# A change to a kernel

A Trainium2 kernel in raw Bass. Each change is traced through the code before it is run; then its result is given, and at the end why.

## The inputs

From the reference program:

~~~python
kernel_name = 'mk_gps_d1_gnn_r8_1d7ac7'
~~~

The reference program's inputs, by name, type and shape:

~~~text
x: float32 [6250, 256]
src: int32 [200000]
dst: int32 [200000]
L0_gnn_W: float32 [256, 256]
L0_gnn_att_src: float32 [4, 64]
L0_gnn_att_dst: float32 [4, 64]
L0_gnn_bias: float32 [256]
L0_mix_W_qkv: float32 [256, 384]
L0_mix_W_out: float32 [128, 256]
L0_mix_b_out: float32 [256]
L0_ffn_W_gat: float32 [256, 16]
L0_ffn_att_src: float32 [4, 4]
L0_ffn_att_dst: float32 [4, 4]
L0_ffn_b_gat: float32 [16]
L0_ffn_ln_gamma: float32 [16]
L0_ffn_ln_beta: float32 [16]
L0_ffn_W1: float32 [4, 256, 512]
L0_ffn_b1: float32 [4, 512]
L0_ffn_W2: float32 [4, 512, 256]
L0_ffn_b2: float32 [4, 256]
L0_ffn_edge_index: int32 [2, 131072]
~~~

## The kernel

This version passes the check below. Parts that the changes do not touch are left out, as marked.

~~~python
from contextlib import ExitStack
import concourse.bass as bass
from concourse import mybir
ALU = mybir.AluOpType
ACT = mybir.ActivationFunctionType
F32 = mybir.dt.float32
BF16 = mybir.dt.bfloat16
F32R = mybir.dt.float32r
I32 = mybir.dt.int32
U16 = mybir.dt.uint16
AX_X = mybir.AxisListType.X
RMAX = bass.bass_isa.ReduceOp.max
P = 128
N = 6250
D = 256
NB = 125
BLOCKS = N // NB
# ... lines 18 to 21 left out
GH, GC = 4, 64
EDGES = 200000
EP = 128
GT = 2
CH = 98
CHUNKS = 8
GROUPS = CH * CHUNKS
# ... lines 29 to 34 stand in the diff
STEPS = -(-PAIRS // (PG * SLOTS)) * SLOTS
LISTED = (STEPS + AHEAD) * PG
LH = LISTED // 2
EL = EP * GT
WHOLE_ROWS = EDGES // EL - (CHUNKS - 1) * CH
# ... lines 40 to 43 left out
MH, MD = 4, 32
MW = MH * MD
XH, XE = 4, 4
XF = XH * XE
XROW = XF + XH
XEDGES = 131072
XT = 4
XEP = XEDGES // P
CLASSES = 10
CB = BLOCKS // CLASSES
CN = CB * NB
XSTEPS = XEP // XT + CLASSES - 1
XRING = 5
# ... lines 57 to 61 left out
class Chain:
    def __init__(self, eng, sem, base=0):
        self.eng, self.sem, self.base, self.n = eng, sem, base, 0
    def also(self, ins):
        ins.then_inc(self.sem, 1)
        self.n += 1
    def link(self, ins):
        self.also(ins)
        self.eng.wait_ge(self.sem, self.base + self.n)
TURNS = (slice(0, 3 * P), slice(3 * P, 6 * P), slice(6 * P, 8 * P))
def sort_units():
# ... lines 73 to 75 left out
    rows = [("up", 1 << j) for j in reversed(range(whole))]
    turn = [("turn", n) for n in range(len(TURNS))]
# ... lines 78 to 81 left out
SORT = sort_units()
OPS = {"sign": 1, "mixed": 4, "up": 2, "turn": 1, "ends": 13, "list": 6, "decode": 12}
MOVES = {"mixed": 1, "up": 1}
SORT_DONE = [sum(OPS[kind] for kind, *_ in SORT[:n]) for n in range(len(SORT) + 1)]
SORT_ROOM = [sum(MOVES.get(kind, kind == "turn" and of == [2]) for kind, *of in SORT[:n]) % 2
             for n in range(len(SORT))]
SORT_OPS = SORT_DONE[-1]
# ... lines 89 to 91 left out
    V = nc.vector
# ... lines 93 to 97 left out
    V = nc.vector
    ch.also(V.tensor_tensor(y[:, :, 0, :], x[:, :, 0, :], x[:, :, 1, :], ALU.min))
    ch.also(V.tensor_tensor(y[:, :, 1, :], x[:, :, 0, :], x[:, :, 1, :], ALU.max))
def each_block(eng, step):
    SOME = 6
    trips = (BLOCKS - 4) // SOME
# ... lines 104 to 110 left out
def bcast(ap, axis, n):
    shape = list(ap.shape)
    shape.insert(axis, n)
    return ap.unsqueeze(axis).to_broadcast(shape)
def three_parts(nc, ch, x, parts):
    V = nc.vector
# ... lines 117 to 130 left out
    V = nc.vector
# ... lines 132 to 139 left out
def build(nc, x, src, dst, W, att_src, att_dst, gbias, W_qkv, W_out, b_out, W_gat, xatt_src, xatt_dst, b_gat,
# ... lines 141 to 146 left out
    with ExitStack() as whole:
        def scope(ctx):
            def sb(name, shape, dt=F32):
                return ctx.enter_context(nc.sbuf_tensor(name, shape, dt))
            def ps(name, shape):
                return ctx.enter_context(nc.psum_tensor(name, shape, F32))
            def sem(name):
                return ctx.enter_context(nc.semaphore(name))
            return sb, ps, sem
        sb, _, sem = scope(whole)
# ... lines 157 to 159 left out
        zeros = sb("zeros", [P, ROW])
# ... lines 161 to 175 left out
        with ExitStack() as first:
            fsb, _, _ = scope(first)
# ... lines 178 to 180 left out
            with ExitStack() as inner:
                isb, _, _ = scope(inner)
# ... lines 183 to 186 left out
                step_group, step_block = listed[0:1, 0:LISTED], listed[32:33]
# ... lines 188 to 209 left out
def tables(nc, scope, x, src, dst, W, att_src, att_dst, xedges, table, x_room, ident, ones, zeros, node, agg, sd_all,
# ... lines 211 to 216 left out
    with ExitStack() as ctx:
        sb, ps, _ = scope(ctx)
        def sem(name):
            used.append(nc.alloc_semaphore(name))
            return used[-1]
        rows = sb("rows", [CH, 2, CHUNKS, EL], I32)
# ... lines 223 to 260 left out
        XB = BLOCKS // XCH
# ... lines 262 to 273 left out
        chain = sem("tables_chain")
# ... lines 275 to 287 left out
        def _(sp):
# ... lines 289 to 308 left out
        def _(pool):
            G = nc.gpsimd
            loose = {"allow_small_or_imprecise_dtypes": True}
            G.memset(rows[:, 0, CHUNKS - 1, :], NOWHERE).then_inc(rows_cleared, 1)
            G.memset(rows[:, 1, CHUNKS - 1, :], 0).then_inc(rows_cleared, 1)
# ... lines 314 to 323 left out
            G.memset(zeros[:], 0.0).then_inc(others_set, 1)
            G.iota(node[:], [[1, NB]], base=0, channel_multiplier=0, **loose).then_inc(others_set, 1)
            G.iota(steps[:, 0:XSTEPS], [[1, XSTEPS]], base=0, channel_multiplier=0, **loose).then_inc(others_set, 1)
# ... lines 327 to 329 left out
        def _(dve):
            V = nc.vector
            ch = Chain(dve, chain)
            def measure(c):
                dve.wait_ge(x_loaded[c], 32)
                bs = slice(c * XB, (c + 1) * XB)
                for n in range(c * XB, (c + 1) * XB):
                    ch.also(V.bn_stats(stats[:, n, :], x_room[0:NB, n, :]))
                dve.wait_ge(chain, ch.n)
                mean_and_variance(nc, ch, stats[:, bs, :], mean[:, bs], rstd[:, bs])
                V.tensor_copy(stats[:, bs, 0], rstd[:, bs]).then_inc(var_ready, 1)
            def invert(c):
                bs = slice(c * XB, (c + 1) * XB)
# ... lines 343 to 352 left out
            V.tensor_scalar(rowsf[:, 0], rows[:, 0], 1.0, None, ALU.mult).then_inc(spread[0], 1)
            V.tensor_scalar(rowsf[:, 1], rows[:, 1], float(N - 1), None, ALU.min).then_inc(spread[1], 1)
            dve.wait_ge(spread[0], 1)
            V.tensor_reduce(ext[:, 0, :], rowsf[:, 0, :, :], AX_X, ALU.max).then_inc(largest, 1)
            ch.link(V.tensor_reduce(ext[:, 1, :], rowsf[:, 0, :, :], AX_X, ALU.min))
            dve.wait_ge(weights_in, 48)
            for n in range(2):
                ch.link(V.tensor_tensor(wprod, w_ext[:, :, 0:D], bcast(att[:, n, :], 1, KC), ALU.mult))
                V.reduce_sum(w_ext[:, :, D + n * GH:D + (n + 1) * GH], wprod.rearrange("p k (h c) -> p k h c", h=GH),
                             AX_X).then_inc(att_folded, 1)
# ... lines 363 to 425 left out
        def _(act):
# ... lines 427 to 446 left out
            def root(c):
                bs = slice(c * XB, (c + 1) * XB)
                act.wait_ge(var_ready, c + 1)
                nc.scalar.activation(rstd[:, bs], stats[:, bs, 0], ACT.Sqrt, bias=eps[:]).then_inc(std_ready, 1)
# ... lines 451 to 455 left out
            for n in range(BLOCKS):
# ... lines 457 to 462 left out
                nc.scalar.copy(sd_all[:, n, 0:2 * GH], psH[:, n % U, D:WIDE]).then_inc(h_kept, 1)
# ... lines 464 to 466 left out
        def _(pe):
# ... lines 468 to 479 left out
            def turn(n):
                pe.wait_ge(normed, n + 1)
                for c in range(KC):
                    last = nc.tensor.transpose(psT[:, n % U, c * NB:(c + 1) * NB], xn[:, n % XN, c * P:(c + 1) * P],
                                               ident[0:NB, 0:NB])
                last.then_inc(turned, 1)
# ... lines 486 to 510 left out
def edges(nc, scope, x, W_qkv, W_out, b_out, gbias, table, xmix, x_room, ident, ones, zeros, node, sd_all, ad_b,
          ex_self, topall, agg, src_i, dst_f, neg_base, step_group, step_block, sweeps, keys, spare, late,
          steps, signs, entries, cls_rel, xs_i, lo_all, hi_all, row):
    with ExitStack() as ctx:
        sb, ps, sem = scope(ctx)
        idx = sb("idx", [EP, SLOTS, ST], I32)
        rel = sb("rel", [EP, SLOTS, ST])
        msg = sb("msg", [EP, SLOTS, ST, ROW])
        hot = sb("hot", [EP, SLOTS, ST, NB])
        hotT = sb("hotT", [NB, 2, ST, EP], BF16)
# ... lines 521 to 527 left out
        kmaxs = sb("kmaxs", [MW, BLOCKS // 2])
# ... lines 529 to 532 left out
        context = sb("context", [MW, MW + 1])
# ... lines 534 to 541 left out
        ex_use = sb("ex_use", [NB, BLOCKS, GH])
        live = sb("live", [NB, 1])
        ext = [spare[:, 720 + n * 2:722 + n * 2] for n in range(3)]
        ext_i = spare[:, 726:728].bitcast(I32)
        step_of_row = steps[:, XSTEPS:]
        stepno = steps[:, 0:XSTEPS]
        below = spare[:, XEP - XSTEPS:].bitcast(BF16).rearrange("p (h k) -> p h k", h=2)
# ... lines 549 to 559 stand in the diff
        gathered = [[sem(f"gathered{u}_{j}") for j in range(ST)] for u in range(SLOTS)]
        assert BLOCKS * (STEPS // SLOTS) * 16 < 65536
        hot_ready = sem("hot_ready")
# ... lines 563 to 568 stand in the diff
        weighed = sem("weighed")
        summed = sem("summed")
        added = sem("added")
        chain = sem("edge_chain")
        moved = sem("moved")
# ... lines 574 to 580 left out
        part_taken = sem("part_taken")
        part_chain = sem("part_chain")
        sort_chain = sem("sort_chain")
# ... lines 584 to 586 left out
        ks_ready = sem("ks_ready")
        kx_ready = sem("kx_ready")
        xs_loaded = [sem(f"xs_loaded{h}") for h in range(2)]
        xin_loaded = [sem(f"xin_loaded{h}") for h in range(2)]
        xo_stored = [sem(f"xo_stored{h}") for h in range(2)]
# ... lines 592 to 599 stand in the diff
        TAKES = {"max": {1: 1, 3: 1, 5: 1}, "max_end": {1: 1, 3: 1, 4: 1}, "context": {1: 1, 2: 1, 4: 1, 5: 1},
                 "context_end": {0: MH, 1: 1, 2: 1, 3: 1, 4: 1}, "mix": {1: 2, 4: 2}, "none": {}}
        assert BLOCKS == 2 * (3 * 8 + 1) == 2 * 25 and TRIPS == 70
        FIRST_TAKE = {}
        taken = 0
        for name, _, trips in PARTS:
            FIRST_TAKE.setdefault(name, taken)
            taken += trips * sum(TAKES[name].values())
        ALL_TAKES = taken
        def takes_done(s, part, t, u):
            per = sum(TAKES[part].values())
            return s * ALL_TAKES + t * per + (FIRST_TAKE[part] + sum(c for w, c in TAKES[part].items() if w <= u))
        SORT_AT = {}
        for name, first_trip, trips in PARTS:
            for k in range(first_trip * SLOTS, (first_trip + trips) * SLOTS):
# ... lines 615 to 620 stand in the diff
        def count(eng):
            return eng.value_load(sweeps[0:1, 0:1], min_val=1, max_val=BLOCKS)
        @block.sync
        def _(sp):
            sp.dma_start(qkv[:], W_qkv.rearrange("(c p) n -> p c n", p=P)).then_inc(mix_loaded, 16)
# ... lines 626 to 643 left out
            with sp.Fori(0, n_sweeps) as s:
                for h in range(2):
                    load_turned(h, h)
                with sp.Fori(0, BLOCKS // 2 - 1) as t:
                    for h in range(2):
                        sp.wait_ge(part_taken, takes_done(s, "context", t, (1, 4)[h]))
                        load_turned(t * 2 + (2 + h), h)
                sp.wait_ge(part_taken, takes_done(s, "context", BLOCKS // 2 - 1, 4))
# ... lines 652 to 655 left out
                with sp.Fori(0, BLOCKS // 2 - 1) as t:
                    for h in range(2):
                        sp.wait_ge(part_taken, takes_done(s, "mix", t, (1, 4)[h]))
# ... lines 659 to 664 left out
                    sp.sem_inc(xo_free, 1)
                for h in range(2):
                    sp.wait_ge(part_taken, takes_done(s, "mix", BLOCKS // 2 - 1, (1, 4)[h]))
# ... lines 668 to 670 left out
                sp.sem_inc(xo_free, 1)
        @block.gpsimd
        def _(pool):
            nc.gpsimd.memset(v_t[:, MW:], 1.0).then_inc(mix_set, 1)
# ... lines 675 to 679 left out
            with pool.Fori(0, n_sweeps) as s:
                with pool.Fori(0, TRIPS) as i:
                    for u in range(SLOTS):
                        pool.wait_ge(staged, s * (STEPS + AHEAD) + i * SLOTS + (u + 1))
                        pool.sem_inc(opened, 1)
                        for j in range(ST):
                            nc.gpsimd.indirect_dma_start(
                                msg[:, u, j, :], None, table[:, :],
                                bass.IndirectOffsetOnAxis(ap=idx[:, u, j:j + 1], axis=0)).then_inc(gathered[u][j], 16)
        @block.scalar
        def _(act):
# ... lines 691 to 705 left out
            def step(s, part, first, t, u):
                k = t * SLOTS + (first * SLOTS + u)
                act.wait_ge(logits, s * STEPS + k + 1)
                nc.scalar.activation(w_p, lg[:, u, :, :], ACT.Exp).then_inc(weights, 1)
                nc.scalar.activation(msg[:, u, :, D:ROW], lg[:, u, :, :], ACT.Exp).then_inc(weights_kept, 1)
# ... lines 711 to 737 left out
        def _(dve):
            V = nc.vector
            V.tensor_copy(node_p, node[0:EP, :]).then_inc(node_kept, 1)
            dve.wait_ge(node_kept, 1)
            dve.sem_inc(moved, 1)
            ch = Chain(dve, shift_chain)
            ch.link(V.memset(live[:], 1.0))
            ch.link(V.tensor_tensor(s_self[:], as_all, ad_m[:, :, 0:GH], ALU.add))
            ch.link(V.scalar_tensor_tensor(s_self[:], s_self[:], SLOPE, s_self[:], ALU.mult, ALU.max))
            ch.link(V.tensor_tensor(s_top, ad_m[:, :, 0:GH], bcast(topall[:], 1, BLOCKS), ALU.add))
            ch.link(V.scalar_tensor_tensor(s_top, s_top, SLOPE, s_top, ALU.mult, ALU.max))
            ch.link(V.scalar_tensor_tensor(ad_m[:, :, GH:], s_self[:], SPREAD, s_top, ALU.add, ALU.min))
            V.tensor_tensor(s_self[:], s_self[:], ad_m[:, :, GH:], ALU.subtract).then_inc(self_shifted, 1)
            dve.wait_ge(self_shifted, 1)
            three_parts(nc, Chain(dve, shift_split), ad_m, ad_b)
# ... lines 753 to 777 stand in the diff
                done = takes_done(s, part, t, u)
                links = Chain(dve, part_chain, s * PART_LINKS)
                if part == "max":
                    take_max(t * 3 + u // 2).then_inc(part_taken, 1)
                if part == "max_end" and u == 1:
                    links.link(take_max(24))
                    dve.wait_ge(part_taken, done - 1)
                    links.link(V.tensor_reduce(peak[:], kmaxs[:], AX_X, ALU.max))
                    V.tensor_scalar(diag, ident[:], peak[:], -1.0, ALU.mult, ALU.mult).then_inc(part_taken, 1)
                links.n = 2
                if part == "max_end" and u == 3:
                    V.tensor_copy(nrow[:], part_of(NB, MW)).then_inc(part_taken, 1)
                if part == "max_end" and u == 4:
                    dve.wait_ge(part_taken, done - 1)
# ... lines 792 to 794 left out
                    V.tensor_copy(wqT, part_of(MW, D)).then_inc(part_taken, 1)
                if part == "context" and u % 3 == 1:
                    V.tensor_tensor(ks[:], part_of(NB, MW), nrow[:], ALU.add).then_inc(ks_ready, 1)
                    V.tensor_copy(v_t[:, 0:MW], part_of(NB, MW, MW)).then_inc(part_taken, 1)
                if part == "context" and u % 3 == 2:
                    dve.wait_ge(part_taken, done - 1)
                    V.tensor_tensor(context[:], context[:], part_of(MW, MW + 1), ALU.add).then_inc(part_taken, 1)
                links.n = 4
                if part == "context_end" and u == 0:
                    dve.wait_ge(part_taken, done - MH)
                    links.link(V.reciprocal(rk[:], context[:, MW:]))
                    for h in range(MH):
                        at = slice(h * MD, (h + 1) * MD)
                        V.tensor_scalar(cbd[at, at], context[at, at], rk[at, :], float(MD) ** -0.5, ALU.mult,
                                        ALU.mult).then_inc(part_taken, 1)
                if part == "context_end" and u == 1:
                    V.tensor_copy(cbdT, part_of(MW, MW)).then_inc(part_taken, 1)
                if part == "context_end" and u == 2:
                    V.tensor_copy(m_sb, part_of(MW, D)).then_inc(part_taken, 1)
                if part == "context_end" and u in (3, 4):
                    V.tensor_copy(meff[u - 3], part_of(P, D)).then_inc(part_taken, 1)
                if part == "mix":
                    h = u // 3
                    dve.wait_ge(xin_loaded[h], s * (32 * (BLOCKS // 2)) + t * 32 + 32)
# ... lines 819 to 825 stand in the diff
            def decode(s, ch, quarter):
                kept = keys[:].bitcast(U16).rearrange("c (h j p a) -> c p h j a", h=2, j=XT, a=2)
                of = slice(quarter * 32, (quarter + 1) * 32)
                cols = slice(quarter * 64, (quarter + 1) * 64)
                xd, q, t = [spare[:, n * 256:(n + 1) * 256] for n in range(3)]
                wide = "c (p h j) -> c p h j"
                def listed(tile):
                    return tile[:, cols, :].rearrange("c s j -> c (s j)")
                ch.link(V.tensor_copy(listed(xs_i).rearrange(wide, h=2, j=XT), kept[:, of, :, :, 0]))
# ... lines 835 to 838 left out
            def sort(s, ch, n):
                kind, *of = SORT[n]
                here, there = rooms(n)
                dve.wait_ge(sort_chain, s * SORT_OPS + SORT_DONE[n])
# ... lines 843 to 851 left out
                if kind == "turn":
                    cols = TURNS[of[0]]
# ... lines 854 to 862 left out
                if kind == "list":
                    at, cls = [spare[:, a * XSTEPS:(a + 1) * XSTEPS] for a in range(2)]
                    dve.wait_ge(xo_free, s * (BLOCKS // 2) + (BLOCKS // 2 + 1))
                    ch.link(V.tensor_scalar(at, part_of(P, XSTEPS), float(XEP // XT - 1), None, ALU.min))
                    ch.link(V.tensor_tensor(cls, stepno, at, ALU.subtract))
                    ch.link(V.tensor_scalar(cls, cls, float(CLASSES - 1), None, ALU.min))
                    ch.also(V.tensor_copy(entries[0:1], cls[0:1]))
                    ch.also(V.tensor_copy(entries[32:33], at[32:33]))
                    ch.link(V.tensor_scalar(cls_rel[:], cls, -float(CB), None, ALU.mult))
                if kind == "decode":
# ... lines 873 to 879 stand in the diff
                ch.link(V.reduce_sum(look[:], psD[:, 0:BESIDE].rearrange("p (j s f) -> p j f s", j=ST, s=3), AX_X))
                ch.link(V.tensor_tensor(lg[:, u, :, :], msg[:, u, :, D:ROW], look[:, :, 0:GH], ALU.add))
# ... lines 882 to 896 stand in the diff
                one_hot(2, s * (STEPS + AHEAD) + 3)
                sorting = Chain(dve, sort_chain, s * SORT_OPS)
                for part, first_trip, trips in PARTS:
                    for t in range(trips):
# ... lines 901 to 907 stand in the diff
                dve.wait_ge(hotT_ready, (s + 1) * (STEPS + 2))
                dve.wait_ge(added, (s + 1) * ((STEPS + 1) * PG) + 1)
                V.tensor_scalar(neg_base[:], neg_base[:], float(-NB), None, ALU.add).then_inc(moved, 1)
                V.tensor_scalar(step_block, step_block, 1, None, ALU.add).then_inc(moved, 1)
                V.memset(live[:], 0.0).then_inc(moved, 1)
                dve.wait_ge(moved, 3 * s + 4)
        @block.tensor
        def _(pe):
            pe.sem_inc(summed, AHEAD)
            pe.sem_inc(added, 1)
            pe.sem_inc(xo_free, 1)
# ... lines 919 to 923 left out
            def turn(u, done, free):
                pe.wait_ge(hot_ready, done)
                if free is not None:
                    pe.wait_ge(hotT_ready, free)
                for j in range(ST):
                    last = nc.tensor.transpose(psT[:, j * EP:(j + 1) * EP], hot[:, u, j, :],
                                               ident[0:EP, 0:EP])
                last.then_inc(hot_turned, 1)
            def blocks_of(at):
                return [pe.value_load(step_block[0:1, bass.ds(at * PG + (PG + n), 1)], min_val=0, max_val=BLOCKS - 1)
                        for n in range(PG)]
            def pick(bs, u, done):
                pe.wait_ge(hotT_ready, done)
                for j in range(ST):
# ... lines 938 to 946 stand in the diff
                                            x_room[:, bass.ds(pair * 2, 2), c * NB:(c + 1) * NB], start=c == 0,
                                            stop=c == KC - 1)
                return last
            def make(s, part, t, u):
                if part == "max" and u % 2 == 0:
                    return make_max(t * 3 + u // 2)
                if part == "max_end" and u == 0:
                    return make_max(24)
                if part == "max_end" and u == 2:
                    return nc.tensor.matmul(beside(NB, MW), ones[0:MW, 0:NB], diag, start=True, stop=True)
                if part == "max_end" and u == 3:
                    for c in range(KC):
                        last = nc.tensor.transpose(beside(MW, P, c * P), qkv[:, c, 0:MW], ident[:])
                    return last
                h = u // 3
                if part == "context" and u % 3 == 0:
                    pe.wait_ge(xs_loaded[h], s * (16 * BLOCKS) + t * 16 + 16)
                    for c in range(KC):
                        last = nc.tensor.matmul(beside(NB, 2 * MW), xs[:, h, c * NB:(c + 1) * NB], qkv[:, c, MW:],
                                                start=c == 0, stop=c == KC - 1)
                    return last
                if part == "context" and u % 3 == 1:
                    pe.wait_ge(kx_ready, s * BLOCKS + t * 2 + (u // 3 + 1))
                    return nc.tensor.matmul(beside(MW, MW + 1), kx[0:NB], v_t[:], start=True, stop=True)
                if part == "context_end" and u == 0:
                    return nc.tensor.transpose(beside(MW, MW), cbd, ident[:])
                if part == "context_end" and u == 1:
                    return nc.tensor.matmul(beside(MW, D), cbdT, wout[:], start=True, stop=True)
                if part == "context_end" and u in (2, 3):
                    return nc.tensor.matmul(beside(P, D), wqT[:, (u - 2) * P:(u - 1) * P], m_sb, start=True,
                                            stop=True)
                if part == "mix" and u % 3 == 0:
                    pe.wait_ge(xs_loaded[h], s * (16 * BLOCKS) + t * 16 + (16 * (BLOCKS // 2) + 16))
                    for c in range(KC):
                        nc.tensor.matmul(beside(NB, D), xs[:, h, c * NB:(c + 1) * NB], meff[c], start=c == 0,
                                         stop=False)
                    return nc.tensor.matmul(beside(NB, D), ones[0:1, 0:NB], bias[:, 0, :], start=False, stop=True)
                return None
            def make_sorted(s, n):
                kind, *of = SORT[n]
                if kind not in ("turn", "list"):
                    return None
                pe.wait_ge(sort_chain, s * SORT_OPS + SORT_DONE[n])
                if kind == "list":
                    for h in range(2):
                        last = nc.tensor.matmul(beside(P, XSTEPS), ones_b, below[:, h, :], start=h == 0, stop=h == 1)
                    return last
                here, _ = rooms(n)
                cols = TURNS[of[0]]
                for c in range(cols.start, cols.stop, P):
                    last = nc.tensor.transpose(beside(P, P, c - cols.start), here[:, c:c + P], ident[:])
                return last
# ... lines 999 to 1028 stand in the diff
                    for t in range(trips):
                        for u in range(SLOTS):
                            step(s, part, first, t, u)
def nodes(nc, scope, xmix, W_gat, xatt_src, xatt_dst, xtable, x_all, ident, agg, ex_self, xnT_all, hg_all, xad_all, row):
    U = 2
    XN = 20
    SOME = 5
# ... lines 1036 to 1038 left out
    with ExitStack() as ctx:
        sb, ps, sem = scope(ctx)
# ... lines 1041 to 1057 left out
        chain = sem("chain_n")
# ... lines 1059 to 1071 left out
        def _(sp):
# ... lines 1073 to 1088 left out
        def _(dve):
# ... lines 1090 to 1100 left out
            def measure(c):
                b = slice(c * HB, (c + 1) * HB)
                dve.wait_ge(chain, ch.n)
# ... lines 1104 to 1118 left out
            for c in range(CHN):
# ... lines 1120 to 1122 left out
                if c == 0:
                    dve.wait_ge(loaded, 48)
                    for n in range(2):
                        ch.link(V.tensor_tensor(wprod[:], wg[:, :, 0:XF], bcast(att[:, n, :], 1, KC), ALU.mult))
                        V.reduce_sum(wg[:, :, XF + n * XH:XF + (n + 1) * XH],
                                     wprod[:].rearrange("p k (h e) -> p k h e", h=XH), AX_X).then_inc(att_folded, 1)
# ... lines 1129 to 1133 left out
            V.tensor_reduce(top[:], hg_all[:, :, XF:].rearrange("p b h -> p h b"), AX_X, ALU.max).then_inc(top_known, 1)
# ... lines 1135 to 1141 left out
        def _(pool):
# ... lines 1143 to 1145 left out
        def _(act):
# ... lines 1147 to 1166 left out
        def _(pe):
            def turn(n):
                pe.wait_ge(normed, n + 1)
                for c in range(KC):
                    last = nc.tensor.transpose(psT[:, n % U, c * NB:(c + 1) * NB], xn[:, n % XN, c * P:(c + 1) * P],
                                               ident[0:NB, 0:NB])
                last.then_inc(turned, 1)
# ... lines 1174 to 1185 left out
def gating_sums_and_experts(nc, scope, xs_i, lo_all, hi_all, step_i, cls_i, cls_rel, xtable, xad_all, W1, b1, W2, b2, ident, zeros, node,
                            xnT, acc, y_dram, row):
    PAIR = 2
    PN = PAIR * NB
    SPAN = 10
    TRIPS = BLOCKS // PAIR
    TAIL = range(TRIPS * SPAN, XSTEPS)
    assert SPAN % XRING == 0 and SPAN % 2 == 0
    RING = [w % XRING for w in range(SPAN)]
    TURN = [w % 3 for w in range(SPAN - 1)] + [1]
    CF = CB * 2 * XH
    CR = CB * XROW
    with ExitStack() as ctx:
        sb, ps, sem = scope(ctx)
        idx = sb("xidx", [P, XRING, XT], I32)
        msg = sb("xmsg", [P, XRING, XT, XROW])
        lg = sb("xlg", [P, XRING, XT, XH])
        hot = sb("xhot", [P, XRING, XT, NB])
        hotT = sb("xhotT", [NB, 3, XT, P])
        hi = sb("xhi", [P, XT, CB])
        prod = sb("xprod", [P, XT, CB, 2 * XH])
        look = sb("xlook", [P, XT, 2 * XH])
        wide = sb("xwide", [P, 3, XT, CB, XROW])
        bid = sb("bid", [P, CB])
        b2f = hot[0:1].rearrange("p s j n -> p (s j n)")[:, 0:XE * D]
        w1 = sb("w1", [P, XE, KC, HID])
        w2 = sb("w2", [P, XE, HC, D])
        b1c = sb("b1c", [P, XE, HC])
        b2k = sb("b2k", [3, XE * D], BF16)
        ones3 = sb("ones3", [3, NB], BF16)
        hid = sb("hid", [P, 2, HC, PN])
        b2p = hid[0:1].rearrange("p s c n -> p (s c n)").bitcast(BF16)[:, 0:3 * XE * D] \
# ... lines 1218 to 1226 stand in the diff
        hi_p = psK[:, 256:256 + XT * CB].rearrange("p (j b) -> p j b", j=XT)
        iotas = sem("iotas_g")
        iotas_kept = sem("iotas_kept")
        chain = sem("chain_g")
        staged = sem("staged_g")
# ... lines 1232 to 1236 left out
        dst_picked = sem("dst_picked_g")
        picked_read = sem("picked_read_g")
        logits = sem("logits_g")
        weights = sem("weights_g")
        weighed = sem("weighed_g")
        widened = sem("widened")
        summed = sem("summed_g")
        added = sem("added_g")
# ... lines 1245 to 1264 left out
        def _(sp):
# ... lines 1266 to 1274 left out
            def store(q, u):
# ... lines 1276 to 1280 left out
                sp.sem_inc(y_free, 1)
# ... lines 1282 to 1286 left out
        def _(pool):
            nc.gpsimd.iota(bid[:], [[1, CB]], base=0, channel_multiplier=0,
                           allow_small_or_imprecise_dtypes=True).then_inc(iotas, 1)
            def gather(k, w):
                u = RING[w % SPAN]
                pool.wait_ge(staged, k + 1)
                pool.sem_inc(opened, 1)
                for j in range(XT):
                    nc.gpsimd.indirect_dma_start(
                        msg[:, u, j, :], None, xtable[:, :],
                        bass.IndirectOffsetOnAxis(ap=idx[:, u, j:j + 1], axis=0)).then_inc(gathered[u], 16)
# ... lines 1298 to 1303 left out
        def _(act):
            act.sem_inc(act_done, HC)
            act.sem_inc(y_free, 2)
            def stage(k, w):
                at = step_at(act, k)
# ... lines 1309 to 1314 left out
            def step(k, w):
                act.wait_ge(logits, k + 1)
                nc.scalar.activation(msg[:, RING[w], :, XF:], lg[:, RING[w], :, :], ACT.Exp).then_inc(weights, 1)
# ... lines 1318 to 1349 left out
        def _(dve):
# ... lines 1351 to 1353 left out
            V.tensor_copy(node_p, node[:]).then_inc(iotas_kept, 1)
# ... lines 1355 to 1357 left out
            ch = Chain(dve, b2_split)
# ... lines 1359 to 1361 left out
                ch.link(V.tensor_copy(b2p[:, n, :], b2f))
            dve.wait_ge(iotas_kept, 3)
            PER = 5
            def one_hot(k, w):
                at = step_at(dve, k)
# ... lines 1367 to 1378 stand in the diff
                at = step_at(dve, k)
                ch = Chain(dve, chain, PER * k)
                blk = bcast(hi_all[:, bass.ds(at, 1), :].rearrange("p a j -> p (a j)"), 2, CB)
                first_of = cls_rel[:, bass.ds(k, 1)]
                ch.also(V.scalar_tensor_tensor(hi[:], blk, first_of, bcast(bid_p, 1, XT), ALU.add, ALU.is_equal))
                if not first:
# ... lines 1385 to 1393 stand in the diff
                ch.link(V.tensor_tensor(l, msg[:, u, :, XF:], look[:, :, 0:XH], ALU.add))
                ch.link(V.scalar_tensor_tensor(l, l, SLOPE, l, ALU.mult, ALU.max))
                assert ch.n == PER
                V.tensor_tensor(l, l, look[:, :, XH:], ALU.subtract).then_inc(logits, 1)
                if exists(k, 3):
                    one_hot(*later(k, w, 3))
                dve.wait_ge(weights, k + 1)
                m = msg[:, u, :, 0:XF].rearrange("p j (h e) -> p j h e", h=XH)
                V.tensor_tensor(m, m, bcast(msg[:, u, :, XF:], 3, XE), ALU.mult).then_inc(weighed, 1)
                dve.wait_ge(weighed, k + 1)
                for j in range(XT):
                    done = V.tensor_tensor(wide[:, TURN[w % SPAN], j], bcast(hi_p[:, j, :], 2, XROW),
# ... lines 1406 to 1412 stand in the diff
            for w in range(1, SPAN):
                step(w, w, 0, False)
            with dve.Fori(1, TRIPS) as i:
                for w in range(SPAN):
# ... lines 1417 to 1426 stand in the diff
            def turn(k, w):
                pe.wait_ge(hot_ready, k + 1)
                if not (isinstance(k, int) and k == 0):
                    pe.wait_ge(hotT_ready, k)
                for j in range(XT):
                    last = nc.tensor.transpose(psT[:, j * P:(j + 1) * P], hot[:, RING[w], j, :], ident[:])
                last.then_inc(hot_turned, 1)
            def pick(k, w):
                c = pe.value_load(cls_i[:, bass.ds(k, 1)], min_val=0, max_val=CLASSES - 1)
                pe.wait_ge(hotT_ready, k + 1)
# ... lines 1437 to 1451 stand in the diff
            def first_products(i, e):
                pe.wait_ge(act_done, i * (XE * HC) + (e * HC + HC))
                for c in range(HC):
                    for kc in range(KC):
                        last = nc.tensor.matmul(psA[:, c, 0:PN], w1[:, e, kc, c * P:(c + 1) * P],
                                                xnT[:, bass.ds(i * PAIR, PAIR), kc * NB:(kc + 1) * NB],
# ... lines 1458 to 1471 left out
            turn(2, 2)
            pe.wait_ge(weights_loaded, 16 * LOADS)
            pe.wait_ge(b2_spread, 16 * 3)
            pe.wait_ge(ones3_set, 1)
            def step(k, w, i=None):
                if exists(k, 1):
                    pick(*later(k, w, 1))
                if i is not None and w % 2 == 0 and w < 2 * XE:
# ... lines 1480 to 1488 stand in the diff
            for w, k in enumerate(TAIL):
                step(k, w % SPAN)
def load_experts(sp, y_dram, y_sb, y_loaded, n, u):
    for p in HALVES:
        sp.dma_start(y_sb[p, u], y_dram[bass.ds(n * XE + 1, XE), p].rearrange("e p f -> p e f")) \
            .then_inc(y_loaded[u], 16)
def gates(nc, scope, b_gat, gamma, beta, hg_all, xad_all, acc, gate, row, y_dram, y_sb, y_loaded):
    with ExitStack() as ctx:
        sb, _, sem = scope(ctx)
# ... lines 1498 to 1509 left out
        chain = sem("chain_h")
# ... lines 1511 to 1514 left out
        def _(sp):
# ... lines 1516 to 1520 left out
        def _(act):
# ... lines 1522 to 1528 left out
        def _(dve):
# ... lines 1530 to 1581 left out
def combine(nc, scope, x_all, gate, y_dram, y_sb, y_loaded, out):
    PAIR = 2
    TRIPS = BLOCKS // PAIR // YSLOTS
    PER = XE * PAIR
    with ExitStack() as ctx:
        _, _, sem = scope(ctx)
        added = sem("y_added")
# ... lines 1589 to 1591 left out
        def _(sp):
            with sp.Fori(1, TRIPS) as i:
                for u in range(YSLOTS):
                    n = i * YSLOTS + u
                    sp.wait_ge(added, (n - (YSLOTS - 1)) * PER)
                    load_experts(sp, y_dram, y_sb, y_loaded, n, u)
        @block.vector
        def _(dve):
            def add(n, u, trip):
                dve.wait_ge(y_loaded[u], trip * 32 + 32)
                for e in range(XE):
                    for h in range(PAIR):
                        xb = x_all[:, bass.ds(n * PAIR + h, 1), :].rearrange("p a d -> p (a d)")
                        g = gate[:, bass.ds(n * PAIR + h, 1), e:e + 1].rearrange("p a d -> p (a d)")
                        if e > 0:
                            dve.wait_ge(added, n * PER + ((e - 1) * PAIR + h + 1))
                        nc.vector.scalar_tensor_tensor(xb, y_sb[:, u, e, h * D:(h + 1) * D], g, xb, ALU.mult, ALU.add) \
                            .then_inc(added, 1)
# ... lines 1610 to 1615 left out
        def _(act):
            ov = out.rearrange("(b p) d -> p b d", p=NB)
            with act.Fori(0, BLOCKS // PAIR) as i:
                act.wait_ge(added, i * PER + PER)
# ... lines 1620 to 1627 left out
def kernel(**inputs):
# ... lines 1629 to 1634 left out
    for name in _INS:
        a = _np.ascontiguousarray(inputs[name])
        arrays[f"in_{name}"] = a
        args.append(nc.dram_tensor(f"in_{name}", a.shape, _mybir.dt.from_np(a.dtype), kind="ExternalInput").ap())
# ... lines 1639 to 1642 left out
~~~

## The check

Each version is built for the chip and then run in the instruction-level simulator with its race detector on. The run must end, and the outputs must be finite and agree with the reference within bounds. A version can fail by a data race, a semaphore race, a deadlock, NaN or inf, wrong values, a read of memory that it has not written, or a refusal by the build. The simulator fills memory that was never written with NaN and refuses most reads of bytes that still belong to an earlier tile.

## Change 1, to the kernel above

~~~diff
--- before.py
+++ after.py
@@ -29,6 +29,7 @@
 ROW = D + GH
 SLOTS = 6
 AHEAD = 4
+SUMS = 3
 PAIRS = GROUPS + BLOCKS - 1
 PG = 2
 ST = PG * GT
@@ -549,11 +550,12 @@
         ones_b = late[:, 4 * MW + 4 * D:4 * MW + 4 * D + P // 2].bitcast(BF16)
         psT = ps("psT_e", [NB, 512])
         psD = ps("psD_e", [EP, 512])
+        psM = ps("psM_e", [P, 512])
         psN = ps("psN_e", [EP, 512])
+        node_p = psN[:, 0:NB]
         psW = ps("psW_e", [EP, 512])
-        node_p = psN[:, 0:NB]
         w_p = psW[:, 0:ST * GH].rearrange("p (j h) -> p j h", j=ST)
-        psS = ps("psS_e", [NB, 2, PG, 512])
+        psS = ps("psS_e", [NB, SUMS, 512])
         as_all, ad_m = sd_all[:, :, 0:GH], sd_all[:, :, GH:]
         staged = sem("staged")
         opened = sem("opened")
@@ -563,6 +565,7 @@
         hot_turned = sem("hot_turned")
         hotT_ready = sem("hotT_ready")
         dst_picked = sem("dst_picked")
+        made = sem("made")
         logits = sem("logits")
         weights = sem("weights")
         weights_kept = sem("weights_kept")
@@ -592,8 +595,10 @@
         xo_free = sem("xo_free")
         block = ctx.enter_context(nc.Block())
         TRIPS = STEPS // SLOTS
+        assert STEPS * PG % SUMS == 0
         PICK = 3 * 2 * GH
         BESIDE = ST * PICK
+        LINKS = 4
         assert TRIPS * SLOTS == STEPS
         PARTS = (("max", 0, 8), ("max_end", 8, 1), ("context", 9, 25), ("context_end", 34, 1), ("mix", 35, 25),
                  ("none", 60, 10))
@@ -615,6 +620,13 @@
                 if k >= SLOTS and k % SLOTS not in TAKES[name] and len(SORT_AT) < len(SORT):
                     SORT_AT[k] = len(SORT_AT)
         assert len(SORT_AT) == len(SORT), (len(SORT_AT), len(SORT))
+        MAKES = {"max": (0, 2, 4), "max_end": (0, 2, 3), "context": (0, 1, 3, 4), "context_end": (0, 1, 2, 3),
+                 "mix": (0, 3), "none": ()}
+        MADE = [0]
+        for name, _, trips in PARTS:
+            for k in range(len(MADE) - 1, len(MADE) - 1 + trips * SLOTS):
+                sorted_next = k + 1 in SORT_AT and SORT[SORT_AT[k + 1]][0] in ("turn", "list")
+                MADE.append(MADE[-1] + (sorted_next or k % SLOTS in MAKES[name]))
         def rooms(n):
             pair = (keys[:], xs_i[:].rearrange("p s j -> p (s j)").bitcast(F32))
             return pair[SORT_ROOM[n]], pair[1 - SORT_ROOM[n]]
@@ -753,25 +765,25 @@
             dve.wait_ge(mix_loaded, 64)
             V.tensor_tensor(bias[:, 0, :], bias[:, 0, :], bias[:, 1, :], ALU.add).then_inc(mix_set, 1)
             n_sweeps = count(dve)
-            PER = 4
             def one_hot(u, done):
                 dve.wait_ge(staged, done)
                 V.tensor_tensor(hot[:, u, :, :], bcast(node_p, 1, ST), bcast(rel[:, u, :], 2, NB),
                                 ALU.is_equal).then_inc(hot_ready, 1)
-            def add(at, bank, s):
-                bs = [dve.value_load(step_block[0:1, bass.ds(at * PG + n, 1)], min_val=0, max_val=BLOCKS - 1)
-                      for n in range(PG)]
+            def added_to(at):
+                return [dve.value_load(step_block[0:1, bass.ds(at * PG + n, 1)], min_val=0, max_val=BLOCKS - 1)
+                        for n in range(PG)]
+            def add(at, bs, s):
                 dve.wait_ge(summed, s * (STEPS + 1) + at + (1 + AHEAD))
                 for n, b in enumerate(bs):
                     to = agg[:, bass.ds(b, 1), :]
                     dve.wait_ge(added, s * ((STEPS + 1) * PG) + at * PG + (n + 1))
-                    V.tensor_tensor(to, to, psS[:, bank, n, 0:ROW].rearrange("p (a r) -> p a r", a=1),
+                    V.tensor_tensor(to, to, psS[:, ((at - 1) * PG + n) % SUMS, 0:ROW].rearrange("p (a r) -> p a r", a=1),
                                     ALU.add).then_inc(added, 1)
             def part_of(rows, cols, at=0):
-                return psD[0:rows, BESIDE + at:BESIDE + at + cols]
+                return psM[0:rows, at:at + cols]
             PART_LINKS = 2 + 2 + 1
             def take_max(t):
-                return V.tensor_reduce(kmaxs[:, bass.ds(t, 1)], part_of(MW, 2 * NB), AX_X, ALU.max)
+                return V.tensor_reduce(kmaxs[:, t:t + 1], part_of(MW, 2 * NB), AX_X, ALU.max)
             def take(s, part, t, u, k):
                 if u not in TAKES[part]:
                     return
@@ -819,7 +831,7 @@
                     dve.wait_ge(xo_free, s * (BLOCKS // 2) + t + 1)
                     V.tensor_tensor(xo[:, h, :], part_of(NB, D), xin[:, h, :], ALU.add).then_inc(part_taken, 1)
                     dve.wait_ge(self_ready, s * BLOCKS + t * 2 + (h + 1))
-                    dve.wait_ge(added, s * ((STEPS + 1) * PG) + k * PG + 1)
+                    dve.wait_ge(added, s * ((STEPS + 1) * PG) + k * PG + (PG + 1))
                     to = agg[:, t * 2 + h, 0:D]
                     V.tensor_tensor(to, to, hin[:, h, :], ALU.add).then_inc(part_taken, 1)
                     dve.wait_ge(part_taken, done)
@@ -873,7 +885,7 @@
                     decode(s, ch, *of)
             def step(s, part, first_trip, t, u, sorting):
                 k = t * SLOTS + (first_trip * SLOTS + u)
-                ch = Chain(dve, chain, s * (PER * STEPS) + k * PER)
+                ch = Chain(dve, chain, s * (LINKS * STEPS) + k * LINKS)
                 for j in range(ST):
                     dve.wait_ge(gathered[u][j], s * (TRIPS * 16) + t * 16 + (first_trip + 1) * 16)
                 dve.wait_ge(dst_picked, s * (STEPS + 1) + k + 1)
@@ -882,15 +894,18 @@
                 ch.link(V.scalar_tensor_tensor(lg[:, u, :, :], lg[:, u, :, :], SLOPE, lg[:, u, :, :], ALU.mult, ALU.max))
                 ch.link(V.scalar_tensor_tensor(lg[:, u, :, :], look[:, :, GH:], 80.0, lg[:, u, :, :], ALU.add, ALU.min))
                 V.tensor_tensor(lg[:, u, :, :], lg[:, u, :, :], look[:, :, GH:], ALU.subtract).then_inc(logits, 1)
-                assert ch.n == PER
+                assert ch.n == LINKS
                 one_hot((u + 3) % SLOTS, s * (STEPS + AHEAD) + k + 4)
+                bs = added_to(k)
+                dve.wait_ge(weights, s * STEPS + k + 1)
+                m = msg[:, u, :, 0:D].rearrange("p j (h c) -> p j h c", h=GH)
+                V.tensor_tensor(m, m, bcast(w_p, 3, GC), ALU.mult).then_inc(weighed, 1)
+                add(k, bs, s)
+                if k > 0 and MADE[k] > MADE[k - 1]:
+                    dve.wait_ge(made, s * MADE[-1] + MADE[k])
                 take(s, part, t, u, k)
                 if k in SORT_AT:
                     sort(s, sorting, SORT_AT[k])
-                dve.wait_ge(weights, s * STEPS + k + 1)
-                m = msg[:, u, :, 0:D].rearrange("p j (h c) -> p j h c", h=GH)
-                V.tensor_tensor(m, m, bcast(w_p, 3, GC), ALU.mult).then_inc(weighed, 1)
-                add(k, (u + 1) % 2, s)
             with dve.Fori(0, n_sweeps) as s:
                 one_hot(0, s * (STEPS + AHEAD) + 1)
                 one_hot(1, s * (STEPS + AHEAD) + 2)
@@ -901,7 +916,7 @@
                         for u in range(SLOTS):
                             step(s, part, first_trip, t, u, sorting)
                 assert sorting.n == SORT_OPS, sorting.n
-                add(STEPS, (STEPS + 1) % 2, s)
+                add(STEPS, added_to(STEPS), s)
                 dve.wait_ge(staged, (s + 1) * (STEPS + AHEAD))
                 dve.wait_ge(dst_picked, (s + 1) * (STEPS + 1))
                 dve.wait_ge(hot_turned, (s + 1) * (STEPS + 3))
@@ -938,9 +953,9 @@
                     last = nc.tensor.matmul(psD[:, j * PICK:(j + 1) * PICK], hotT[:, u % 2, j, :],
                                             ad_b[:, bass.ds(bs[j // GT], 1)].rearrange("p a s f -> p (a s f)"),
                                             start=True, stop=True)
-                return last
+                last.then_inc(dst_picked, 1)
             def beside(rows, cols, at=0):
-                return psD[0:rows, BESIDE + at:BESIDE + at + cols]
+                return psM[0:rows, at:at + cols]
             def make_max(pair):
                 for c in range(KC):
                     last = nc.tensor.matmul(beside(MW, 2 * NB), qkv[:, c, MW:2 * MW],
@@ -999,30 +1014,32 @@
             def step(s, part, first, t, u):
                 k = t * SLOTS + (first * SLOTS + u)
                 bs = blocks_of(k + 1)
-                pe.wait_ge(logits, s * STEPS + k + 1)
-                if u in TAKES[part]:
-                    pe.wait_ge(part_taken, takes_done(s, part, t, u))
-                if k in SORT_AT and SORT[SORT_AT[k]][0] in ("turn", "list"):
-                    pe.wait_ge(sort_chain, s * SORT_OPS + SORT_DONE[SORT_AT[k] + 1])
-                picked = pick(bs, u + 1, s * (STEPS + 2) + k + 2)
-                made = make_sorted(s, SORT_AT[k + 1]) if k + 1 in SORT_AT else make(s, part, t, u)
-                (made or picked).then_inc(dst_picked, 1)
-                pe.wait_ge(added, s * ((STEPS + 1) * PG) + k * PG + 1)
+                pe.wait_ge(chain, s * (LINKS * STEPS) + k * LINKS + 1)
+                pick(bs, u + 1, s * (STEPS + 2) + k + 2)
+                turn((u + 3) % SLOTS, s * (STEPS + 3) + k + 4, s * (STEPS + 2) + k + 3)
                 pe.wait_ge(weighed, s * STEPS + k + 1)
                 pe.wait_ge(weights_kept, s * STEPS + k + 1)
                 for j in range(ST):
-                    last = nc.tensor.matmul(psS[:, u % 2, j // GT, 0:ROW], hot[:, u, j, :], msg[:, u, j, :],
+                    if j % GT == 0:
+                        pe.wait_ge(added, s * ((STEPS + 1) * PG) + k * PG + (j // GT + 1))
+                    last = nc.tensor.matmul(psS[:, (k * PG + j // GT) % SUMS, 0:ROW], hot[:, u, j, :], msg[:, u, j, :],
                                             start=j % GT == 0, stop=j % GT == GT - 1)
                 last.then_inc(summed, 1)
-                turn((u + 3) % SLOTS, s * (STEPS + 3) + k + 4, s * (STEPS + 2) + k + 3)
+                if MADE[k + 1] > MADE[k]:
+                    if u in TAKES[part]:
+                        pe.wait_ge(part_taken, takes_done(s, part, t, u))
+                    if k in SORT_AT and SORT[SORT_AT[k]][0] in ("turn", "list"):
+                        pe.wait_ge(sort_chain, s * SORT_OPS + SORT_DONE[SORT_AT[k] + 1])
+                    sorts = make_sorted(s, SORT_AT[k + 1]) if k + 1 in SORT_AT else None
+                    (sorts or make(s, part, t, u)).then_inc(made, 1)
             with pe.Fori(0, n_sweeps) as s:
                 turn(0, s * (STEPS + 3) + 1, None)
                 turn(1, s * (STEPS + 3) + 2, s * (STEPS + 2) + 1)
-                pick(blocks_of(0), 0, s * (STEPS + 2) + 1).then_inc(dst_picked, 1)
+                pick(blocks_of(0), 0, s * (STEPS + 2) + 1)
                 turn(2, s * (STEPS + 3) + 3, s * (STEPS + 2) + 2)
                 pe.wait_ge(added, s * ((STEPS + 1) * PG) + 1)
                 for n in range(PG):
-                    last = nc.tensor.matmul(psS[:, 1, n, 0:ROW], zeros[:, 0:NB], zeros[:, 0:ROW], start=True,
+                    last = nc.tensor.matmul(psS[:, (n - PG) % SUMS, 0:ROW], zeros[:, 0:NB], zeros[:, 0:ROW], start=True,
                                             stop=True)
                 last.then_inc(summed, 1)
                 for part, first, trips in PARTS:
@@ -1218,9 +1235,9 @@
             .rearrange("p (s n) -> p s n", s=3)
         y_room = sb("y_room", [NB, 2, PAIR, D])
         psT = ps("psT_g", [NB, 512])
-        psD = ps("psD_g", [P, 512])
+        psD = ps("psD_g", [P, 2, 512])
         psK = ps("psK", [P, 512])
-        psS = ps("psS_g", [NB, 2, 512])
+        psS = ps("psS_g", [NB, 512])
         psA = ps("psA", [P, HC, 256])
         psY = ps("psY", [NB, PAIR, D])
         node_p, bid_p = psK[:, 0:NB], psK[:, 128:128 + CB]
@@ -1367,12 +1384,12 @@
                 V.tensor_tensor(hot[:, RING[w], :, :], bcast(node_p, 1, XT),
                                 bcast(lo_all[:, bass.ds(at, 1), :].rearrange("p a j -> p (a j)"), 2, NB),
                                 ALU.is_equal).then_inc(hot_ready, 1)
-            def add(k, bank):
+            def add(k):
                 c = dve.value_load(cls_i[:, bass.ds(k, 1)], min_val=0, max_val=CLASSES - 1)
                 dve.wait_ge(summed, k + 1)
                 to = acc[:, bass.ds(c * CB, CB), :]
                 dve.wait_ge(added, k + 2)
-                V.tensor_tensor(to, to, psS[:, bank, 0:CR].rearrange("p (b r) -> p b r", b=CB), ALU.add) \
+                V.tensor_tensor(to, to, psS[:, 0:CR].rearrange("p (b r) -> p b r", b=CB), ALU.add) \
                     .then_inc(added, 1)
             def step(k, w, visit, first):
                 u = RING[w % SPAN]
@@ -1385,9 +1402,9 @@
                     dve.wait_ge(widened, k)
                 ch.link(V.scalar_tensor_tensor(hi_p, blk, first_of, bcast(bid_p, 1, XT), ALU.add, ALU.is_equal))
                 dve.wait_ge(dst_picked, k + 1)
-                V.tensor_tensor(prod[:], psD[:, 0:XT * CF].rearrange("p (j b f) -> p j b f", j=XT, b=CB),
+                V.tensor_tensor(prod[:], psD[:, w % 2, 0:XT * CF].rearrange("p (j b f) -> p j b f", j=XT, b=CB),
                                 bcast(hi[:], 3, 2 * XH), ALU.mult).then_inc(picked_read, 1)
-                dve.wait_ge(picked_read, k + 1)
+                dve.wait_ge(picked_read, k + 2)
                 ch.link(V.reduce_sum(look[:], prod[:].rearrange("p j b f -> p j f b"), AX_X))
                 dve.wait_ge(gathered[u], (visit * RING.count(u) + (w // XRING + 1)) * (16 * XT))
                 l = lg[:, u, :, :]
@@ -1406,7 +1423,7 @@
                                            bcast(msg[:, u, j, :], 1, CB), ALU.mult)
                 done.then_inc(widened, 1)
                 if not first:
-                    add(k - 1, (w - 1) % 2)
+                    add(k - 1)
             for a in range(3):
                 one_hot(a, a)
             step(0, 0, 0, True)
@@ -1417,10 +1434,11 @@
                     step(i * SPAN + w, w, i, False)
             for w, k in enumerate(TAIL):
                 step(k, w, TRIPS, False)
-            add(XSTEPS - 1, (len(TAIL) - 1) % 2)
+            add(XSTEPS - 1)
         @block.tensor
         def _(pe):
             pe.sem_inc(added, 2)
+            pe.sem_inc(picked_read, 1)
             for h in range(PAIR):
                 last = nc.tensor.matmul(psY[:, h, :], zeros[:, 0:NB], zeros[:, 0:D], start=True, stop=True)
             last.then_inc(y_ready, 1)
@@ -1437,15 +1455,15 @@
                 if not (isinstance(k, int) and k == 0):
                     pe.wait_ge(picked_read, k)
                 for j in range(XT):
-                    last = nc.tensor.matmul(psD[:, j * CF:(j + 1) * CF], hotT[:, TURN[w], j, :],
+                    last = nc.tensor.matmul(psD[:, w % 2, j * CF:(j + 1) * CF], hotT[:, TURN[w], j, :],
                                             xad_all[:, bass.ds(c * CB, CB), :].rearrange("p b f -> p (b f)"),
                                             start=True, stop=True)
                 last.then_inc(dst_picked, 1)
             def sums(k, w):
                 pe.wait_ge(widened, k + 1)
-                pe.wait_ge(added, k + 1)
+                pe.wait_ge(added, k + 2)
                 for j in range(XT):
-                    last = nc.tensor.matmul(psS[:, w % 2, 0:CR], hot[:, RING[w], j, :],
+                    last = nc.tensor.matmul(psS[:, 0:CR], hot[:, RING[w], j, :],
                                             wide[:, TURN[w], j].rearrange("p b r -> p (b r)"),
                                             start=j == 0, stop=j == XT - 1)
                 last.then_inc(summed, 1)
@@ -1480,9 +1498,9 @@
                     first_products(i, w // 2)
                 if i is not None and w % 2 == 1 and w >= 3:
                     second_products(i, (w - 3) // 2)
-                sums(k, w)
                 if exists(k, 3):
                     turn(*later(k, w, 3))
+                sums(k, w)
             with pe.Fori(0, TRIPS) as i:
                 for w in range(SPAN):
                     step(i * SPAN + w, w, i)
~~~

### Trace

1. Hunks in order.
 - `SUMS = 3`.
 - Edges PSUM: new `psM`; `psS` goes from `[NB,2,PG,512]` to `[NB,3,512]`; `node_p` only moves up.
 - New semaphore `made`, constant `LINKS`, and the tables `MAKES` and `MADE`.
 - Edges DVE: `added_to`/`add` with the bank modulo 3, `part_of` on `psM`, `take_max` with a static slice, the mix wait on `added` raised by PG, and `take`/`sort` moved after `add`.
 - Edges PE: `pick` increments `dst_picked`, waits on `chain`, `turn` before the sums, per-block `added` waits, and makes last with their own `made`.
 - Gating: `psD` gets two banks, `psS` one; `picked_read` starts at 1; the `added` wait is one higher; `turn` precedes `sums`.

2. PSUM space. Edges before: T, D, N, W plus four for `psS`, 8 banks. After: T, D, M, N, W plus three, 8. Gating moves one bank from `psS` to `psD`, so its total is unchanged. The widest `psM` use is a turn of 384 columns, under 512.

3. Bank ring in edges. Let g = 2k+n; `sums` of step k writes bank g%3. `assert TRIPS == 70` gives STEPS 420, and 840%3 is 0. The zero matmuls use (n-2)%3 = 1,2. `add(0)` reads ((0-1)*2+n)%3 = 1,2, which agrees. `added` starts at 1, so after index g is added it is g+4. The previous tenant of a bank is g-3, needing g+1 = 2k+n+1; the PE waits for exactly `k*PG + (j // GT + 1)`.
 - k=0: waits 1 and 2, banks 0 and 1; bank 1 held the zeros n=0, added when the count is 2.
 - k=200: g=400,401, banks 1,2; previous tenants 397,398, waits 401,402.
 - k=419: g=838,839, banks 1,2; waits 839,840. `add(420)` then reads (838+n)%3 = 1,2.
 While the PE writes bank 2k%3, DVE may read (2k-2)%3 or (2k-1)%3, both different. A new sweep begins with base+1, which is all earlier adds.

4. Can that wait lock? Block 1 of sums k needs the first operation of `add(k)`. DVE issues it after `weighed` of k, and it needs only `summed` through k-1. No cycle.

5. `psD` in edges. The PE waits `chain >= ...k*LINKS + 1`, the link on `reduce_sum(look...)`, the only printed reader of `psD` now that `part_of` has left. `ch.n` counts four links: reduce, add, and two scalar_tensor_tensor. Only then does pick k+1 overwrite, and DVE waits `dst_picked` k+2 in the next step. The increment sits on the pick's last matmul, and matmuls complete in order.

6. Does every `made` wait have an increment? `make` returns instructions for max 0,2,4; max_end 0,2,3; context 0,1,3,4; context_end 0..3; mix 0,3. `MAKES` is the same set, and `take` fires one slot later each time. context_end u=0 takes only SBUF data, and its predecessor u=5 makes nothing, so no wait. A sort at k+1 needs (k+1)%6 outside TAKES, so its own make, at step k, never coincides with a make in `MAKES`; no step makes twice. Only turn/list sorts count, and `make_sorted` returns for just those. `k` is a Python integer on both engines, since the trips loops are `range`. At k=419 `MADE[420]` exists, and the sweep base is `MADE[-1]`.

7. Dropped waits. The PE used to wait on `part_taken` in every taking step; now only when that step also makes. In max, step 1 takes from `psM` and step 2 makes with 2 not in TAKES. What holds the new write back? Step 2 first passes `pe.wait_ge(weighed, ...k + 1)`, and the DVE multiply carrying that increment comes after the step-1 take. The Trainium skill, in its PSUM page, calls VectorE's queue strict FIFO, with engine-attached updates firing on completion; thus the reading take is behind it. The same dependence is used for data by `done.then_inc(widened, 1)`, which covers four writes by the last. max_end u=2 reading `diag`, context u=3, and mix u=0 reading `meff[1]` follow the same route. No DVE instruction here reads across that shortcut without its own wait.

8. Takes that feed back. context u=1: DVE waits `made`, writes `ks`, `v_t`; the PE at u=1 waits `part_taken`, then `kx_ready`, so `v_t` is ready and `psM` read out. At u=2 DVE waits `made`, so the next overwrite of `v_t` at u=4 follows the matmul that read it. context_end 0..3 all have u in TAKES and keep their direct wait.

9. Move of `take` after `add`: could ScalarE wait on a take before producing weights? The printed `step` does both Exp right after `logits`, so DVE's `weights` wait does not need the take. The mix wait becomes k*2+3, the value left by `add(k)` itself: satisfied, and it orders the read of `agg`. The following `part_taken, done` wait orders the next add.

10. Early `turn(k+3)` in edges. It needs `hot_ready` k+4, from `one_hot` in DVE step k before `weights`, and `hotT_ready` k+3. The ScalarE copy is in omitted lines. Printed needs of DVE step k reach only PE step k-1, so nothing printed makes that copy depend on sums k. Hot slot (k+3)%6 was last used at k-3, whose sum was covered by `add(k-1)` waiting through k-2.

11. Gating `psD`. `picked_read` is 1 plus reads. Pick k waits k, so reads 0..k-2 are done; bank k%2 was last k-2. DVE waits k+2 for its own read k. Parity: SPAN 10 is even, the tail starts at 250 with w=0, and DVE's w up to 14 keeps parity with the PE's w%10. The sem_inc precedes the PE's first pick, hence precedes any DVE increment: no ambiguous wait. 160 columns fit a bank.

12. Gating `psS`. `added` is 2 plus adds; sums k waits k+2, all adds 0..k-1. DVE does `add(k-1)` after `widened` k and needs only sums k-1. k=0 is met by the initial 2; k=264 waits 266, given by add 263; the final add 264 waits `summed` 265. One bank suffices.

13. Gating `turn` before `sums`: `one_hot(k+3)` is issued before `weights`, and needs no sums k. The ScalarE copy and staging are not printed; nothing printed makes them wait on sums k. Renames: `PER` in edges is gone, its printed uses are `LINKS`; the one in gating is local and intact.

14. Weighing: every printed count meets its new base. The riskiest access is the PE's rewrite of `psM` without a `part_taken` wait, closed by `pe.wait_ge(weighed, s * STEPS + k + 1)` and VectorE's FIFO. Remaining doubt lies in omitted ScalarE lines. The forecast is a pass.

Verdict before the run: it passes the check (chance of passing: 82 in 100).

### Result

The version passed the check. It also gave the right result on a Trainium2 chip.

## Why change 1 passed

A near version failed with a data race:

~~~text
PsumBankConflict: PSUM bank conflict (core 0): DVE READ(psM_e) and the earlier PE WRITE(psM_e) both use PSUM bank 2, partitions 0-31, and nothing orders them: the earlier instruction is PE instruction #2272 and engine DVE is only synchronized with PE instructions through #2258.
Prior Instruction I-47760 :  PE Matmult out=[dt.float32@psM_e_set:[[512, 125], [1, 256]]] in=[dt.float32@qkv_set+512:[[768, 128], [1, 256]], dt.float32@xs_set+375:[[500, 128], [1, 125]]] start_tensor_calc=False stop_tensor_calc=True tile_size=(128, 128) tile_position=(0, 0)  update:S[made]++1
[cut]
~~~

From that version to this one:

~~~diff
--- before.py
+++ after.py
@@ -1029,4 +1029,6 @@
                     if u in TAKES[part]:
                         pe.wait_ge(part_taken, takes_done(s, part, t, u))
+                    if k in SORT_AT and SORT[SORT_AT[k]][0] in ("turn", "list"):
+                        pe.wait_ge(sort_chain, s * SORT_OPS + SORT_DONE[SORT_AT[k] + 1])
                     sorts = make_sorted(s, SORT_AT[k + 1]) if k + 1 in SORT_AT else None
                     (sorts or make(s, part, t, u)).then_inc(made, 1)
~~~

The easiest place to break is a step where a sort and an ordinary make meet. In "context", `TAKES` has 1, 2, 4 and 5, so a sort may fall at u=3. `MAKES` also has u=3, and there the PE writes `psM`. In DVE step k the sort comes last, after the multiply that increments `weighed`. So `pe.wait_ge(weighed, s * STEPS + k + 1)` does not hold the PE behind the sort's read of `psM`. Since 3 is not in `TAKES["context"]`, no `part_taken` wait applies either. What holds is `pe.wait_ge(sort_chain, s * SORT_OPS + SORT_DONE[SORT_AT[k] + 1])`, which waits until the sort placed at step k, number `SORT_AT[k]`, has finished.

The near version lacks just that wait. Its message names a PE write of 125 by 256 from `xs_set+375` with `S[made]++1`: the second chunk of h=1, which is context u=3. The DVE reader is not identified. It is likely a sort "turn" reading the transposes made one step before; that code is left out, though the "list" kind visibly reads `part_of(P, XSTEPS)`.

The rule comes from the message, and the PSUM page of the Trainium skill agrees: two engines may not be in one bank and quadrant unordered.

The trace in hindsight. The forecast was right, but for this risk the reason given was incomplete. Step 6 counted the makes correctly, including sorts, yet no step quotes the `sort_chain` wait that the near version lacks. Step 14 is false where it calls the `psM` rewrite "closed by" the `weighed` wait and VectorE's FIFO. At context u=3 a sort of the same step reads `psM` after `weighed`, and only the `sort_chain` wait orders it. Step 7 covers takes of earlier steps, not that sort. The other numbers recount correctly: 840 % 3 = 0, waits 839 and 840 at k=419, 160 columns, wait 266 at k=264. Steps 10 and 13 rested on left-out ScalarE lines; the pass settles those for the simulator, and the chip run gave the right result.

To carry over. When makes get their own semaphore and move after the sums, check for each step that writes the shared bank every reader issued in that same step, sorts as well as takes, and find the wait that follows that reader rather than an earlier instruction.
